# A change to a kernel

A Trainium2 kernel in Tile. Each change is traced through the code before it is run; then its result is given, and at the end why.

## The inputs

From the reference program:

~~~python
kernel_name = 'mk_adj_resnorm_d2_adj_512_bfedf4'
def setup_inputs(seed: int = 0):
    np.random.seed(seed)
    _w = jnp.asarray
    def _rec_inputs():
        import jax
        import jax.numpy as jnp
        _gk = jax.random.key(seed)
        x = -0.0003929 + 0.9999 * jax.random.normal(jax.random.fold_in(_gk, 1), (64, 256, 512), jnp.float32)
        _a = jax.random.bernoulli(jax.random.fold_in(_gk, 2), 0.125, (64, 256, 256))
        _a = jnp.logical_or(_a, jnp.swapaxes(_a, -1, -2))
        _a = jnp.logical_or(_a, jnp.eye(256, dtype=bool))
        _af = _a.astype(jnp.float32)
        _af = _af * jax.random.uniform(jax.random.fold_in(_gk, 3), (64, 256, 256), jnp.float32, 0.05, 1)
        adj = _af
        _nm = jnp.ones((64, 256), dtype=bool)
        nodemask = jnp.where(_nm, 1.0, 0.0).astype(jnp.float32)
        return x, adj, nodemask
    x, adj, nodemask = _rec_inputs()
    def _L0_gnn_setup():
        import jax, jax.numpy as jnp
        import numpy as np
        EPS = 1e-06
        key = jax.random.key(seed)
        k1, k2, k3 = jax.random.split(key, 3)
        B, N, F, O = (8, 4096, 512, 512)
        x = jax.random.normal(k1, (B, N, F), dtype=jnp.float32)
        adj = jax.random.uniform(k2, (B, N, N), dtype=jnp.float32)
        W = jax.random.normal(k3, (O, 2 * F), dtype=jnp.float32) * (1.0 / np.sqrt(2 * F))
        return {'x': x, 'adj': adj, 'W': W}
    _L0_gnn_all = _L0_gnn_setup()
    _L0_gnn_in = {k: v for k, v in _L0_gnn_all.items() if k in ('W', )}
    del _L0_gnn_all
    def _L1_gnn_setup():
        import jax, jax.numpy as jnp
        import numpy as np
        B, N, IN_DIM, ATT_DIM = (2, 8192, 512, 512)
        key = jax.random.key(seed)
        k1, k2, k3, k4 = jax.random.split(key, 4)
        X = jax.random.normal(k1, (B, N, IN_DIM), dtype=jnp.float32)
        adj = jax.random.uniform(k2, (B, N, N), dtype=jnp.float32)
        mask = jnp.ones((B, N), dtype=jnp.float32)
        Wqk = jax.random.normal(k3, (IN_DIM, 2 * ATT_DIM), dtype=jnp.float32) / np.sqrt(IN_DIM)
        Wv = jax.random.normal(k4, (IN_DIM, IN_DIM), dtype=jnp.float32) / np.sqrt(IN_DIM)
        return {'X': X, 'adj': adj, 'mask': mask, 'Wqk': Wqk, 'Wv': Wv}
    _L1_gnn_all = _L1_gnn_setup()
    _L1_gnn_in = {k: v for k, v in _L1_gnn_all.items() if k in ('Wqk', 'Wv', )}
    del _L1_gnn_all
    return {
        "x": x,
        "adj": adj,
        "nodemask": nodemask,
        "L0_gnn_W": _L0_gnn_in["W"],
        "L1_gnn_Wqk": _L1_gnn_in["Wqk"],
        "L1_gnn_Wv": _L1_gnn_in["Wv"],
    }
~~~

## The kernel

This version passes the check below.

~~~python
from contextlib import ExitStack
import concourse.bass as bass
import concourse.tile as tile
from concourse import mybir
from concourse._compat import with_exitstack
from concourse.masks import make_identity
F32 = mybir.dt.float32
AF = mybir.ActivationFunctionType
OP = mybir.AluOpType
AX = mybir.AxisListType
P = 128
G = 4
DEG_EPS = 1e-6
LN_EPS = 1e-5
@with_exitstack
def resnorm_kernel(
    ctx: ExitStack,
    tc: tile.TileContext,
    x: bass.AP,
    x_t: bass.AP,
    adj: bass.AP,
    adj_t: bass.AP,
    mask_t: bass.AP,
    w_t: bass.AP,
    wqk_t: bass.AP,
    wv: bass.AP,
    out: bass.AP,
):
    nc = tc.nc
    B, N, F = x.shape
    A = wqk_t.shape[0] // 2
    NT, NF, NA = N // P, F // P, A // P
    inv_scale = 1.0 / float(A) ** 0.5
    const = ctx.enter_context(tc.tile_pool(name="const", bufs=1))
    pool = ctx.enter_context(tc.tile_pool(name="pool", bufs=2))
    small = ctx.enter_context(tc.tile_pool(name="small", bufs=4))
    ps_mm = ctx.enter_context(tc.tile_pool(name="ps_mm", bufs=6, space=bass.MemoryType.PSUM))
    ps_tp = ctx.enter_context(tc.tile_pool(name="ps_tp", bufs=2, space=bass.MemoryType.PSUM))
    xs, adjs, rows, xTs, adjms, rdegs, x1s, x1Ts, scores, probs = ({} for _ in range(10))
    def load(g):
        xTs[g] = pool.tile([P, NF, N], F32, name="xT", bufs=3)
        nc.sync.dma_start(xTs[g], x_t[g].rearrange("(c p) n -> p c n", p=P))
        adjs[g] = pool.tile([P, NT, N], F32, name="adj", bufs=4)
        nc.sync.dma_start(adjs[g], adj_t[g].rearrange("(t p) i -> p t i", p=P))
        rows[g] = pool.tile([P, NT, N], F32, name="rows", bufs=3)
        nc.sync.dma_start(rows[g], adj[g].rearrange("(t p) j -> p t j", p=P))
        xs[g] = pool.tile([P, NT, F], F32, name="x", bufs=3)
        nc.sync.dma_start(xs[g], x[g].rearrange("(t p) f -> p t f", p=P))
    load(0)
    w_sb = const.tile([P, 2 * NF, F], F32, name="w_sb")
    for h in (1, 0):
        nc.scalar.dma_start(
            w_sb[:, h * NF:(h + 1) * NF, :],
            w_t[h * F:(h + 1) * F, :].rearrange("(c p) o -> p c o", p=P),
        )
    mask_sb = const.tile([P, NT, B], F32, name="mask_sb")
    nc.sync.dma_start(mask_sb, mask_t)
    load(1)
    wv_sb = const.tile([P, NF, F], F32, name="wv_sb")
    nc.gpsimd.dma_start(wv_sb, wv.rearrange("(c p) o -> p c o", p=P))
    ident = const.tile([P, P], F32, name="ident")
    make_identity(nc, ident)
    eps = const.tile([P, 1], F32, name="eps")
    nc.vector.memset(eps, LN_EPS)
    m_sb = const.tile([P, NF, F], F32, name="m_sb")
    def make_m():
        wqk = const.tile([P, 2 * NA, F], F32, name="wqk")
        nc.scalar.dma_start(wqk, wqk_t.rearrange("(a p) f -> p a f", p=P))
        for c in range(NF):
            ps = ps_mm.tile([P, F], F32, name="mm")
            for a in range(NA):
                nc.tensor.matmul(ps, wqk[:, a, c * P:(c + 1) * P], wqk[:, NA + a, :],
                                 start=(a == 0), stop=(a == NA - 1))
            nc.scalar.copy(m_sb[:, c, :], ps)
    def transpose_rows(src, dst):
        for t in range(NT):
            ps = ps_tp.tile([P, NF, P], F32, name="tp")
            for c in range(NF):
                nc.tensor.transpose(ps[:, c, :], src[:, t, c * P:(c + 1) * P], ident)
            nc.scalar.copy(dst[:, :, t * P:(t + 1) * P], ps)
    def project(xT, t, w, c0=0):
        ps = ps_mm.tile([P, F], F32, name="mm")
        for c in range(NF):
            nc.tensor.matmul(ps, xT[:, c, t * P:(t + 1) * P], w[:, c0 + c, :], start=(c == 0), stop=(c == NF - 1))
        return ps
    def aggregate(a, rows, t):
        ps = ps_mm.tile([P, F], F32, name="mm")
        for j in range(NT):
            nc.tensor.matmul(ps, a[:, j, t * P:(t + 1) * P], rows[:, j, :],
                             start=(j == 0), stop=(j == NT - 1))
        return ps
    def layer_norm(src, dst):
        mv = small.tile([P, NT, 2], F32, name="mv")
        for t in range(NT):
            st = small.tile([P, 6], F32, name="st")
            nc.vector.bn_stats(st, src[:, t, :])
            nc.vector.bn_aggr(mv[:, t, :], st)
        rstd = small.tile([P, NT], F32, name="rstd")
        nc.scalar.activation(rstd, mv[:, :, 1], AF.Sqrt, bias=eps)
        nc.vector.reciprocal(rstd, rstd)
        for t in range(NT):
            nc.vector.tensor_scalar(dst[:, t, :], src[:, t, :], mv[:, t, 0:1], rstd[:, t:t + 1],
                                    op0=OP.subtract, op1=OP.mult)
    def prepare(g):
        deg = small.tile([P, NT], F32, name="deg")
        r = rows.pop(g)
        for t in range(NT):
            nc.scalar.activation(r[:, t, :], r[:, t, :], AF.Copy, accum_out=deg[:, t:t + 1])
        rdegs[g] = small.tile([P, NT], F32, name="rdeg")
        nc.vector.tensor_scalar(rdegs[g], deg, DEG_EPS, None, op0=OP.max)
        nc.vector.reciprocal(rdegs[g], rdegs[g])
        adjms[g] = pool.tile([P, NT, N], F32, name="adjm", bufs=3)
        for j in range(NT):
            nc.gpsimd.tensor_scalar(adjms[g][:, j, :], adjs[g][:, j, :], mask_sb[:, j, g:g + 1], None,
                                    op0=OP.mult)
    def layer0(g):
        xT = xTs.pop(g)
        y = pool.tile([P, NT, F], F32, name="y")
        for t in range(NT):
            nc.scalar.copy(y[:, t, :], project(xT, t, w_sb, NF))
        own = pool.tile([P, NT, F], F32, name="own")
        for t in range(NT):
            nc.scalar.copy(own[:, t, :], project(xT, t, w_sb))
        adj, rdeg, xg = adjs.pop(g), rdegs.pop(g), xs.pop(g)
        for t in range(NT):
            z = aggregate(adj, y, t)
            nc.vector.scalar_tensor_tensor(own[:, t, :], z, rdeg[:, t:t + 1], own[:, t, :],
                                           op0=OP.mult, op1=OP.add)
            nc.vector.scalar_tensor_tensor(own[:, t, :], own[:, t, :], 0.0, xg[:, t, :],
                                           op0=OP.max, op1=OP.add)
        x1s[g] = pool.tile([P, NT, F], F32, name="x1", bufs=G + 3)
        layer_norm(own, x1s[g])
    def score(g):
        if g % G == 0:
            scores[g // G] = small.tile([P, NT, G], F32, name="scores", bufs=2)
        w = scores[g // G]
        x1 = x1s[g]
        agg = pool.tile([P, NT, F], F32, name="agg")
        adjm = adjms.pop(g)
        for t in range(NT):
            nc.scalar.copy(agg[:, t, :], aggregate(adjm, x1, t))
        x1Ts[g] = pool.tile([P, NF, N], F32, name="x1T", bufs=G + 2)
        transpose_rows(x1, x1Ts[g])
        for t in range(NT):
            q = project(x1Ts[g], t, m_sb)
            nc.vector.scalar_tensor_tensor(agg[:, t, :], q, 1.0, agg[:, t, :], op0=OP.mult, op1=OP.mult,
                                           accum_out=w[:, t, g % G:g % G + 1])
    def softmax_rows(k):
        w = scores.pop(k)
        nc.vector.scalar_tensor_tensor(w, w, inv_scale, mask_sb[:, :, k * G:(k + 1) * G],
                                       op0=OP.mult, op1=OP.mult)
        wr = ps_tp.tile([G, NT, P], F32, name="tp")
        for t in range(NT):
            nc.tensor.transpose(wr[:, t, :], w[:, t, :], ident)
        top = small.tile([G, 1], F32, name="top")
        nc.vector.reduce_max(top, wr.rearrange("g t p -> g (t p)"), axis=AX.X)
        nc.vector.tensor_scalar(top, top, -1.0, None, op0=OP.mult)
        e = small.tile([G, NT, P], F32, name="e", bufs=2)
        total = small.tile([G, 1], F32, name="total")
        nc.scalar.activation(e, wr, AF.Exp, bias=top, accum_out=total)
        nc.vector.reciprocal(total, total)
        nc.vector.tensor_scalar(e, e, total, None, op0=OP.mult)
        return e
    def softmax_cols(k, e):
        ps = ps_tp.tile([P, NT, G], F32, name="tp")
        for t in range(NT):
            nc.tensor.transpose(ps[:, t, :], e[:, t, :], ident[:G, :G])
        probs[k] = small.tile([P, NT, G], F32, name="probs", bufs=2)
        nc.vector.tensor_copy(probs[k], ps)
    def finish(g):
        x1, x1T, p = x1s.pop(g), x1Ts.pop(g), probs[g // G]
        o = pool.tile([P, NT, F], F32, name="o", bufs=3)
        for t in range(NT):
            v = project(x1T, t, wv_sb)
            nc.vector.scalar_tensor_tensor(o[:, t, :], v, p[:, t, g % G:g % G + 1], x1[:, t, :],
                                           op0=OP.mult, op1=OP.add)
        layer_norm(o, o)
        nc.gpsimd.dma_start(out[g].rearrange("(t p) f -> p t f", p=P), o)
    prepare(0)
    for i in range(B + G + 1):
        if i + 2 < B:
            load(i + 2)
        if i + 1 < B:
            prepare(i + 1)
        if i < B:
            layer0(i)
        if i == 0:
            make_m()
        k, at = divmod(i - G - 1, G)
        e = softmax_rows(k) if at == 0 and 0 <= k < B // G else None
        if 0 <= i - 1 < B:
            score(i - 1)
        if e is not None:
            softmax_cols(k, e)
        if 0 <= i - 1 - G < B:
            finish(i - 1 - G)
def kernel(x, adj, nodemask, L0_gnn_W, L1_gnn_Wqk, L1_gnn_Wv):
    import numpy as np
    import concourse.bacc as bacc
    from concourse.bass_utils import run_bass_kernel_spmd
    B, N, F = x.shape
    nc = bacc.Bacc("TRN2", target_bir_lowering=False, num_devices=1)
    given = {
        "x": np.ascontiguousarray(x),
        "x_t": np.ascontiguousarray(np.transpose(x, (0, 2, 1))),
        "adj": np.ascontiguousarray(adj),
        "adj_t": np.ascontiguousarray(np.transpose(adj, (0, 2, 1))),
        "mask_t": np.ascontiguousarray(np.transpose(np.reshape(nodemask, (B, N // P, P)), (2, 1, 0))),
        "w_t": np.ascontiguousarray(np.transpose(L0_gnn_W)),
        "wqk_t": np.ascontiguousarray(np.transpose(L1_gnn_Wqk)),
        "wv": np.ascontiguousarray(L1_gnn_Wv),
    }
    args = [nc.dram_tensor(n, a.shape, mybir.dt.from_np(a.dtype), kind="ExternalInput").ap()
            for n, a in given.items()]
    args.append(nc.dram_tensor("out", (B, N, F), F32, kind="ExternalOutput").ap())
    with tile.TileContext(nc) as tc:
        resnorm_kernel(tc, *args)
    r = run_bass_kernel_spmd(nc, [given], core_ids=[0])
    return r.results[0]["out"]
~~~

## The check

Each version is built for the chip and then run in the instruction-level simulator with its race detector on. The run must end, and the outputs must be finite and agree with the reference within bounds. A version can fail by a data race, a semaphore race, a deadlock, NaN or inf, wrong values, a read of memory that it has not written, or a refusal by the build. The simulator fills memory that was never written with NaN and refuses most reads of bytes that still belong to an earlier tile. Tile gives a tile its slot at its first write; tiles of one tag take their slots in the order in which the code first writes them, while other ready work may be reordered; a deadlock over slots is found when the kernel is built.

## Change 1, to the kernel above

~~~diff
--- before.py
+++ after.py
@@ -1,3 +1,4 @@
+from collections import deque
 from contextlib import ExitStack
 import concourse.bass as bass
 import concourse.tile as tile
@@ -5,13 +6,15 @@
 from concourse._compat import with_exitstack
 from concourse.masks import make_identity
 F32 = mybir.dt.float32
+BF16 = mybir.dt.bfloat16
 AF = mybir.ActivationFunctionType
 OP = mybir.AluOpType
 AX = mybir.AxisListType
 P = 128
-G = 4
+Q = 32
 DEG_EPS = 1e-6
 LN_EPS = 1e-5
+A11, A12, S1, S2, S3, S4, A21, A22 = range(8)
 @with_exitstack
 def resnorm_kernel(
     ctx: ExitStack,
@@ -30,182 +33,535 @@
     B, N, F = x.shape
     A = wqk_t.shape[0] // 2
     NT, NF, NA = N // P, F // P, A // P
+    H, HF = NF // 2, F // 2
+    NP = B // 2
+    assert NT == 2 and NF == 4 and B % 2 == 0
     inv_scale = 1.0 / float(A) ** 0.5
+    nc.scalar.preload_act_table_set("natural_log_exp_and_others")
     const = ctx.enter_context(tc.tile_pool(name="const", bufs=1))
-    pool = ctx.enter_context(tc.tile_pool(name="pool", bufs=2))
+    pool = ctx.enter_context(tc.tile_pool(name="pool", bufs=1))
     small = ctx.enter_context(tc.tile_pool(name="small", bufs=4))
-    ps_mm = ctx.enter_context(tc.tile_pool(name="ps_mm", bufs=6, space=bass.MemoryType.PSUM))
-    ps_tp = ctx.enter_context(tc.tile_pool(name="ps_tp", bufs=2, space=bass.MemoryType.PSUM))
-    xs, adjs, rows, xTs, adjms, rdegs, x1s, x1Ts, scores, probs = ({} for _ in range(10))
-    def load(g):
-        xTs[g] = pool.tile([P, NF, N], F32, name="xT", bufs=3)
-        nc.sync.dma_start(xTs[g], x_t[g].rearrange("(c p) n -> p c n", p=P))
-        adjs[g] = pool.tile([P, NT, N], F32, name="adj", bufs=4)
-        nc.sync.dma_start(adjs[g], adj_t[g].rearrange("(t p) i -> p t i", p=P))
-        rows[g] = pool.tile([P, NT, N], F32, name="rows", bufs=3)
-        nc.sync.dma_start(rows[g], adj[g].rearrange("(t p) j -> p t j", p=P))
-        xs[g] = pool.tile([P, NT, F], F32, name="x", bufs=3)
-        nc.sync.dma_start(xs[g], x[g].rearrange("(t p) f -> p t f", p=P))
-    load(0)
-    w_sb = const.tile([P, 2 * NF, F], F32, name="w_sb")
-    for h in (1, 0):
-        nc.scalar.dma_start(
-            w_sb[:, h * NF:(h + 1) * NF, :],
-            w_t[h * F:(h + 1) * F, :].rearrange("(c p) o -> p c o", p=P),
-        )
-    mask_sb = const.tile([P, NT, B], F32, name="mask_sb")
-    nc.sync.dma_start(mask_sb, mask_t)
-    load(1)
-    wv_sb = const.tile([P, NF, F], F32, name="wv_sb")
-    nc.gpsimd.dma_start(wv_sb, wv.rearrange("(c p) o -> p c o", p=P))
+    psum = ctx.enter_context(tc.tile_pool(name="psum", bufs=1, space=bass.MemoryType.PSUM))
+    dram = ctx.enter_context(tc.tile_pool(name="dram", bufs=2, space=bass.MemoryType.DRAM))
+    banks = [psum.tile([P, 2, F], F32, name=f"bank{k}") for k in range(4)]
+    (adjs, rows, xs, Xs, inner0, rdegs, sumsA, sumsM, owns, ys, zs, aggs, vs, x1Ts, inner1, scores, columns,
+     rows_w, probs) = ({} for _ in range(19))
+    late_work, spare = deque(), [0.0]
+    def tick(us):
+        spare[0] = min(spare[0] + us, 1.5)
+        while late_work and spare[0] > 0.0:
+            cost, work = late_work.popleft()
+            spare[0] -= cost
+            work()
+    def flush():
+        while late_work:
+            late_work.popleft()[1]()
+    def soon(us=0.7):
+        spare[0] -= us
+    def run(order, **units):
+        for name in order.split():
+            units[name].pop(0)()
+    queued = [None]
+    def mm(ps, a, b, start=False):
+        i = nc.tensor.matmul(ps, a, b, start=start, stop=True, skip_group_check=True)
+        tc.keep_in_program_order(i)
+        queued[0] = i.ins
+    def first(out, in_):
+        return tc.keep_in_program_order(nc.sync.dma_start(out, in_))
+    dma = [first]
+    def load_adj(j):
+        adjs[j] = pool.tile([P, 2, NT, N], F32, name="adj", bufs=2)
+        for k in range(2):
+            dma[0](adjs[j][:, k], adj_t[2 * j + k].rearrange("(t p) i -> p t i", p=P))
+    def load_rows(j):
+        rows[j] = pool.tile([P, 2, NT, N], F32, name="rows")
+        for k in range(2):
+            dma[0](rows[j][:, k], adj[2 * j + k].rearrange("(t p) j -> p t j", p=P))
+    def load_x(j):
+        xs[j] = pool.tile([P, 2, NT, F], F32, name="x")
+        for k in range(2):
+            dma[0](xs[j][:, k], x[2 * j + k].rearrange("(t p) f -> p t f", p=P))
+    def tiles_of(X, k, t):
+        return X[:, k, (A11 if t == 0 else A21):(A12 if t == 0 else A22) + 1].rearrange(
+            "p h e n -> p (h e) n")
+    def load_xT(j):
+        Xs[j] = pool.tile([P, 2, 8, H, P], F32, name="xT")
+        for k in range(2):
+            src = x_t[2 * j + k].rearrange("(c p) (t n) -> t p c n", p=P, t=NT)
+            for t in range(NT):
+                dma[0](tiles_of(Xs[j], k, t), src[t])
+    w0 = const.tile([P, 2 * NF, F], F32, name="w0")
+    w1 = const.tile([P, 2 * NF, F], F32, name="w1")
+    setup = ExitStack()
+    sp = setup.enter_context(tc.tile_pool(name="setup", bufs=1))
+    wqk = sp.tile([P, 2 * NA, F], F32, name="wqk")
+    for a in range(NA):
+        src = wqk_t.rearrange("(h a p) f -> a p h f", p=P, h=2)[a]
+        first(wqk.rearrange("p (h a) f -> a p h f", h=2)[a], src)
+    w0_of = w_t.rearrange("(k h p) o -> k p h o", p=P, h=H)
+    for k in (0, 2):
+        first(w0[:, k * H:(k + 1) * H, :], w0_of[k])
+    load_xT(0)
+    for k in (3, 1):
+        first(w0[:, k * H:(k + 1) * H, :], w0_of[k])
+    load_adj(0)
+    load_rows(0)
+    load_x(0)
+    mask_sb = const.tile([P, B, NT], F32, name="mask_sb")
+    first(mask_sb, mask_t)
+    first(w1[:, NF:, :], wv.rearrange("(c p) o -> p c o", p=P))
+    dma[0] = nc.sync.dma_start
     ident = const.tile([P, P], F32, name="ident")
     make_identity(nc, ident)
     eps = const.tile([P, 1], F32, name="eps")
     nc.vector.memset(eps, LN_EPS)
-    m_sb = const.tile([P, NF, F], F32, name="m_sb")
-    def make_m():
-        wqk = const.tile([P, 2 * NA, F], F32, name="wqk")
-        nc.scalar.dma_start(wqk, wqk_t.rearrange("(a p) f -> p a f", p=P))
-        for c in range(NF):
-            ps = ps_mm.tile([P, F], F32, name="mm")
-            for a in range(NA):
-                nc.tensor.matmul(ps, wqk[:, a, c * P:(c + 1) * P], wqk[:, NA + a, :],
-                                 start=(a == 0), stop=(a == NA - 1))
-            nc.scalar.copy(m_sb[:, c, :], ps)
-    def transpose_rows(src, dst):
+    wide = [const.tile([P, Q], F32, name=f"wide{k}") for k in (0, 1)]
+    for w in wide:
+        nc.vector.memset(w, 0.0)
+    ones = const.tile([1, P], BF16, name="ones")
+    nc.vector.memset(ones, 1.0)
+    def fill(pair):
+        for k in range(2):
+            mm(pair[:, k].rearrange("p (a n) -> p a n", n=P), ones,
+               ones[:, None, :].to_broadcast([1, F // P, P]), start=True)
+    for pair in banks:
+        fill(pair)
+    def weight_product(c, ps):
+        def unit(a):
+            def go():
+                mm(ps, wqk[:, a, c * P:(c + 1) * P], wqk[:, NA + a, :], start=(a == 0))
+                if a == NA - 1:
+                    nc.scalar.copy(w1[:, c, :], ps)
+                tick(0.85)
+            return go
+        return [unit(a) for a in range(NA)]
+    def weight_sums(w, name):
+        b11, b21, b12, b22 = (w[:, k * H:(k + 1) * H, :] for k in range(4))
+        t1, t2, t4 = (const.tile([P, H, F], F32, name=f"{name}{k}") for k in (1, 2, 4))
+        it = const.tile([P, 3, 3, HF], F32, name=f"{name}i")
+        sides = {"B22": b22, "T2": t2, "T3": b12, "T4": t4}
+        nc.vector.tensor_sub(t1, b12, b11)
+        nc.vector.tensor_sub(t2, b22, t1)
+        nc.vector.tensor_sub(b12, b22, b12)
+        nc.vector.tensor_sub(t4, b21, t2)
+        both = w[:, :NF, :].rearrange("p (h e) f -> p h e f", h=2)
+        for b, k in ((both, slice(0, 2)), (t1[:, None], slice(2, 3))):
+            c11, c12, c21, c22 = (b[:, :, e, h * HF:(h + 1) * HF] for e in range(2) for h in range(2))
+            i1, i2, i4 = (it[:, r, k] for r in range(3))
+            nc.vector.tensor_sub(i1, c12, c11)
+            nc.vector.tensor_sub(i2, c22, i1)
+            nc.vector.tensor_sub(c12, c22, c12)
+            nc.vector.tensor_sub(i4, c21, i2)
+        for n, (p, b) in enumerate((("P1", b11), ("P2", b21), ("P5", t1))):
+            sides[p] = {"B11": b[:, 0, :HF], "B21": b[:, 1, :HF], "B22": b[:, 1, HF:], "T3": b[:, 0, HF:],
+                        "T1": it[:, 0, n], "T2": it[:, 1, n], "T4": it[:, 2, n]}
+        return sides
+    def outer_sums(X, eng, ks=slice(0, 2)):
+        a = lambda s: X[:, ks, s]
+        eng.tensor_add(a(S1), a(A21), a(A22))
+        eng.tensor_sub(a(S2), a(S1), a(A11))
+        eng.tensor_sub(a(S3), a(A11), a(A21))
+        eng.tensor_sub(a(S4), a(A12), a(S2))
+    def inner_sums(X, name, eng):
+        i = pool.tile([P, 4, 3, P], F32, name=name)
+        a11, a12, a21, a22 = (X[:, k, A11:S1 + 1, e] for k in range(2) for e in range(2))
+        eng.tensor_add(i[:, 0], a21, a22)
+        eng.tensor_sub(i[:, 1], i[:, 0], a11)
+        eng.tensor_sub(i[:, 2], a11, a21)
+        eng.tensor_sub(i[:, 3], a12, i[:, 1])
+        return i
+    def adj_sums(j):
+        a, s = adjs[j], pool.tile([P, 4, 2, P], F32, name="sa", bufs=2)
+        a11, a21, a12, a22 = (a[:, :, t, h * P:(h + 1) * P] for t in range(2) for h in range(2))
+        nc.gpsimd.tensor_add(s[:, 0], a21, a22)
+        nc.gpsimd.tensor_sub(s[:, 1], s[:, 0], a11)
+        nc.gpsimd.tensor_sub(s[:, 2], a11, a21)
+        nc.gpsimd.tensor_sub(s[:, 3], a12, s[:, 1])
+        return {"A11": a11, "A12": a12, "A22": a22, "S1": s[:, 0], "S2": s[:, 1], "S3": s[:, 2], "S4": s[:, 3]}
+    def mask_adj(j):
+        for k in range(2):
+            for t in range(NT):
+                nc.scalar.activation(adjs[j][:, k, t], adjs[j][:, k, t], AF.Copy,
+                                     scale=mask_sb[:, 2 * j + k, t:t + 1])
+    def degrees(j):
+        deg = small.tile([P, 2, NT], F32, name="deg")
+        r = rows.pop(j)
+        for k in range(2):
+            for t in range(NT):
+                nc.scalar.activation(r[:, k, t], r[:, k, t], AF.Copy, accum_out=deg[:, k, t:t + 1])
+        rdegs[j] = small.tile([P, 2, NT], F32, name="rdeg")
+        nc.vector.tensor_scalar(rdegs[j], deg, DEG_EPS, None, op0=OP.max)
+        nc.vector.reciprocal(rdegs[j], rdegs[j])
+    def inner(p, n, X, I, sides, w, q, done=None):
+        b = sides[p]
+        s = lambda r: I[:, r, n]
+        lo, hi = w[:, :HF], w[:, HF:]
+        fifth = small.tile([P, HF], F32, name="fifth", bufs=2)
+        def first_two():
+            mm(hi, s(0), b["T1"], start=True)
+            mm(lo, X[:, 0, n, 0], b["B11"])
+            nc.scalar.copy(q[:, 0, :HF], lo)
+            tick(0.85)
+        def second():
+            mm(lo, s(1), b["T2"])
+            nc.scalar.copy(q[:, 0, HF:], lo)
+            tick(0.43)
+        def third():
+            mm(lo, s(2), b["T3"])
+            nc.scalar.copy(q[:, 1].rearrange("p (h f) -> p h f", h=2),
+                           lo[:, None, :].to_broadcast([P, 2, HF]))
+            nc.scalar.copy(fifth, hi)
+            mm(q[:, 0, :HF], X[:, 0, n, 1], b["B21"])
+            tick(0.85)
+        def last_two():
+            mm(q[:, 1, :HF], X[:, 1, n, 1], b["T4"])
+            mm(q[:, 0, HF:], s(3), b["B22"])
+            nc.vector.tensor_add(q[:, :, HF:], q[:, :, HF:], fifth[:, None, :].to_broadcast([P, 2, HF]))
+            soon()
+            if done:
+                done()
+            tick(0.85)
+        return [first_two, second, third, last_two]
+    def outer(ps, k, X, slot, b, done=None):
+        def unit(e):
+            def go():
+                mm(ps[:, k], X[:, k, slot, e], b[:, e])
+                if e == H - 1 and done:
+                    done(k)
+                tick(0.85)
+            return go
+        return [unit(e) for e in range(H)]
+    def sums_T(val):
+        b11, b12, b21, b22 = (val[:, :, t, h * HF:(h + 1) * HF] for t in range(NT) for h in range(2))
+        tv = pool.tile([P, 4, 2, HF], F32, name="tv")
+        t1, t2, t3, t4 = (tv[:, r] for r in range(4))
+        nc.vector.tensor_sub(t1, b12, b11)
+        nc.vector.tensor_sub(t2, b22, t1)
+        nc.vector.tensor_sub(t3, b22, b12)
+        nc.vector.tensor_sub(t4, b21, t2)
+        soon(4.0)
+        return {"B11": b11, "B21": b21, "B22": b22, "T1": t1, "T2": t2, "T3": t3, "T4": t4}
+    def gather(a, w, dst, u, p5, p2):
+        r11, r12, r21, r22 = (dst[:, :, t, h * HF:(h + 1) * HF] for t in range(NT) for h in range(2))
+        def twice(ps, s, b, start=True):
+            for k in range(2):
+                mm(ps[:, k * HF:(k + 1) * HF], a[s][:, k], w[b][:, k], start=start and k == 0)
+        def of(ps):
+            return ps.rearrange("p (k f) -> p k f", k=2)
+        def u1():
+            twice(u, "A11", "B11")
+            nc.scalar.copy(r11, of(u))
+            tick(0.85)
+        def g2():
+            twice(p2, "A12", "B21")
+            nc.vector.tensor_add(r11, of(p2), r11)
+            soon()
+            tick(0.85)
+        def g5():
+            twice(p5, "S1", "T1")
+            tick(0.85)
+        def u2():
+            twice(u, "S2", "T2", start=False)
+            nc.scalar.copy(r12, of(u))
+            tick(0.85)
+        def u3():
+            twice(u, "S3", "T3", start=False)
+            nc.scalar.copy(r22, of(u))
+            nc.vector.tensor_add(r22, of(p5), r22)
+            soon()
+            tick(0.85)
+        def g3():
+            twice(p5, "S4", "B22", start=False)
+            nc.vector.tensor_add(r12, of(p5), r12)
+            soon()
+            tick(0.85)
+        def u4():
+            twice(u, "A22", "T4", start=False)
+            nc.scalar.copy(r21, of(u))
+            tick(0.85)
+        return dict(a=[u1], b=[g2], c=[g5], d=[u2], e=[u3], f=[g3], g=[u4])
+    def layer_norm(src, mv, n):
+        def stats(t):
+            st = small.tile([P, 6], F32, name="st")
+            nc.vector.bn_stats(st, src[:, t])
+            nc.vector.bn_aggr(mv[:, t], st)
+        def scale():
+            rstd = small.tile([P, n], F32, name="rstd")
+            nc.scalar.activation(rstd, mv[:, :, 1], AF.Ln, bias=eps)
+            nc.scalar.activation(rstd, rstd, AF.Exp, scale=-0.5)
+            shift = small.tile([P, n], F32, name="shift")
+            nc.vector.scalar_tensor_tensor(shift, mv[:, :, 0], -1.0, rstd, op0=OP.mult, op1=OP.mult)
+            for t in range(n):
+                nc.scalar.activation(src[:, t], src[:, t], AF.Identity, bias=shift[:, t:t + 1],
+                                     scale=rstd[:, t:t + 1])
+        return [(0.8, lambda t=t: stats(t)) for t in range(n)], [(0.2, scale)]
+    def norm0(j):
+        own, z, rdeg = owns[j], zs.pop(j), rdegs.pop(j)
+        x1Ts[j] = pool.tile([P, 2, 8, H, P], F32, name="x1T")
+        work = []
+        def combine(k, t):
+            o = own[:, k, t]
+            nc.vector.scalar_tensor_tensor(o, z[:, k, t], rdeg[:, k, t:t + 1], o, op0=OP.mult, op1=OP.add)
+            nc.vector.scalar_tensor_tensor(o, o, 0.0, xs[j][:, k, t], op0=OP.max, op1=OP.add)
+        for k in range(2):
+            mv = small.tile([P, NT, 2], F32, name="mv")
+            stats, scale = layer_norm(own[:, k], mv, NT)
+            for t in range(NT):
+                work += [(1.5, lambda k=k, t=t: combine(k, t)), stats[t]]
+            work += scale
+        if j < NP - 1:
+            turns = [(1.4, lambda k=k: transpose_rows(own[:, k], x1Ts[j], k)) for k in range(2)]
+            work = work[:6] + turns[:1] + work[6:] + turns[1:]
+        late_work.extend(work)
+    def transpose_rows(src, X, k):
+        sq = pool.tile([P, P // Q, NF, NT, Q], F32, name="sq")
         for t in range(NT):
-            ps = ps_tp.tile([P, NF, P], F32, name="tp")
+            nc.vector.transpose(sq[:, :, :, t, :].rearrange("p b c q -> p c b q"), src[:, t, :])
+        for a in range(P // Q):
+            for b in range(P // Q):
+                for t in range(NT):
+                    nc.sync.dma_start(tiles_of(X, k, t)[b * Q:(b + 1) * Q, :, a * Q:(a + 1) * Q],
+                                      sq[a * Q:(a + 1) * Q, b, :, t])
+    def scale_scores(j, to):
+        nc.vector.scalar_tensor_tensor(to, scores.pop(j), inv_scale, mask_sb[:, 2 * j:2 * j + 2, :],
+                                       op0=OP.mult, op1=OP.mult)
+    def send_scores(j):
+        w = columns[j] = wide[j % 2]
+        scale_scores(j, w[:, :2 * NT].rearrange("p (k t) -> p k t", k=2))
+        turned = small.tile([P, Q], F32, name="turned", bufs=2)
+        nc.vector.transpose(turned, w)
+        soon(0.4)
+        d = dram.tile([2 * NT, P], F32, name="d")
+        for a in range(P // Q):
+            nc.sync.dma_start(d[:, a * Q:(a + 1) * Q], turned[a * Q:a * Q + 2 * NT, :])
+        row = rows_w[j] = small.tile([P, 2, N], F32, name="row", bufs=1)
+        nc.sync.dma_start(row, d.rearrange("(k t) p -> k (t p)", k=2).partition_broadcast(P))
+    def softmax(j):
+        w, row = columns.pop(j), rows_w.pop(j)
+        top = small.tile([P, 2], F32, name="top")
+        nc.vector.reduce_max(top, row, axis=AX.X, negate=True)
+        total = small.tile([P, 2], F32, name="total")
+        p = probs[j] = small.tile([P, 2, NT], F32, name="probs", bufs=2)
+        for k in range(2):
+            nc.scalar.activation(row[:, k], row[:, k], AF.Exp, bias=top[:, k:k + 1],
+                                 accum_out=total[:, k:k + 1])
+            nc.scalar.activation(p[:, k], w[:, k * NT:(k + 1) * NT], AF.Exp, bias=top[:, k:k + 1])
+        nc.vector.reciprocal(total, total)
+        nc.vector.tensor_tensor(p, p, total[:, :, None].to_broadcast([P, 2, NT]), op=OP.mult)
+    def finish(j):
+        v, x1 = vs[j], owns.pop(j)
+        work = []
+        def add(k, t):
+            nc.vector.scalar_tensor_tensor(v[:, k, t], v[:, k, t], probs[j][:, k, t:t + 1], x1[:, k, t],
+                                           op0=OP.mult, op1=OP.add)
+        def store(k):
+            nc.sync.dma_start(out[2 * j + k].rearrange("(t p) f -> p t f", p=P), v[:, k])
+        for k in range(2):
+            mv = small.tile([P, NT, 2], F32, name="mv")
+            stats, scale = layer_norm(v[:, k], mv, NT)
+            for t in range(NT):
+                work += [(0.7, lambda k=k, t=t: add(k, t)), stats[t]]
+            work += scale + [(0.0, lambda k=k: store(k))]
+        late_work.extend(work)
+    def turn_last(X, x1, k, ps):
+        for t in range(NT):
             for c in range(NF):
-                nc.tensor.transpose(ps[:, c, :], src[:, t, c * P:(c + 1) * P], ident)
-            nc.scalar.copy(dst[:, :, t * P:(t + 1) * P], ps)
-    def project(xT, t, w, c0=0):
-        ps = ps_mm.tile([P, F], F32, name="mm")
-        for c in range(NF):
-            nc.tensor.matmul(ps, xT[:, c, t * P:(t + 1) * P], w[:, c0 + c, :], start=(c == 0), stop=(c == NF - 1))
-        return ps
-    def aggregate(a, rows, t):
-        ps = ps_mm.tile([P, F], F32, name="mm")
-        for j in range(NT):
-            nc.tensor.matmul(ps, a[:, j, t * P:(t + 1) * P], rows[:, j, :],
-                             start=(j == 0), stop=(j == NT - 1))
-        return ps
-    def layer_norm(src, dst):
-        mv = small.tile([P, NT, 2], F32, name="mv")
+                tc.keep_in_program_order(
+                    nc.tensor.transpose(ps[:, t, c * P:(c + 1) * P], x1[:, k, t, c * P:(c + 1) * P], ident))
+            copy = nc.scalar.copy if t else nc.vector.tensor_copy
+            copy(tiles_of(X, k, t), ps[:, t].rearrange("p (c n) -> p c n", c=NF))
+    def softmax_last(j, k, w, ps):
+        wr = ps[:1, 0, :N]
         for t in range(NT):
-            st = small.tile([P, 6], F32, name="st")
-            nc.vector.bn_stats(st, src[:, t, :])
-            nc.vector.bn_aggr(mv[:, t, :], st)
-        rstd = small.tile([P, NT], F32, name="rstd")
-        nc.scalar.activation(rstd, mv[:, :, 1], AF.Sqrt, bias=eps)
-        nc.vector.reciprocal(rstd, rstd)
-        for t in range(NT):
-            nc.vector.tensor_scalar(dst[:, t, :], src[:, t, :], mv[:, t, 0:1], rstd[:, t:t + 1],
-                                    op0=OP.subtract, op1=OP.mult)
-    def prepare(g):
-        deg = small.tile([P, NT], F32, name="deg")
-        r = rows.pop(g)
-        for t in range(NT):
-            nc.scalar.activation(r[:, t, :], r[:, t, :], AF.Copy, accum_out=deg[:, t:t + 1])
-        rdegs[g] = small.tile([P, NT], F32, name="rdeg")
-        nc.vector.tensor_scalar(rdegs[g], deg, DEG_EPS, None, op0=OP.max)
-        nc.vector.reciprocal(rdegs[g], rdegs[g])
-        adjms[g] = pool.tile([P, NT, N], F32, name="adjm", bufs=3)
-        for j in range(NT):
-            nc.gpsimd.tensor_scalar(adjms[g][:, j, :], adjs[g][:, j, :], mask_sb[:, j, g:g + 1], None,
-                                    op0=OP.mult)
-    def layer0(g):
-        xT = xTs.pop(g)
-        y = pool.tile([P, NT, F], F32, name="y")
-        for t in range(NT):
-            nc.scalar.copy(y[:, t, :], project(xT, t, w_sb, NF))
-        own = pool.tile([P, NT, F], F32, name="own")
-        for t in range(NT):
-            nc.scalar.copy(own[:, t, :], project(xT, t, w_sb))
-        adj, rdeg, xg = adjs.pop(g), rdegs.pop(g), xs.pop(g)
-        for t in range(NT):
-            z = aggregate(adj, y, t)
-            nc.vector.scalar_tensor_tensor(own[:, t, :], z, rdeg[:, t:t + 1], own[:, t, :],
-                                           op0=OP.mult, op1=OP.add)
-            nc.vector.scalar_tensor_tensor(own[:, t, :], own[:, t, :], 0.0, xg[:, t, :],
-                                           op0=OP.max, op1=OP.add)
-        x1s[g] = pool.tile([P, NT, F], F32, name="x1", bufs=G + 3)
-        layer_norm(own, x1s[g])
-    def score(g):
-        if g % G == 0:
-            scores[g // G] = small.tile([P, NT, G], F32, name="scores", bufs=2)
-        w = scores[g // G]
-        x1 = x1s[g]
-        agg = pool.tile([P, NT, F], F32, name="agg")
-        adjm = adjms.pop(g)
-        for t in range(NT):
-            nc.scalar.copy(agg[:, t, :], aggregate(adjm, x1, t))
-        x1Ts[g] = pool.tile([P, NF, N], F32, name="x1T", bufs=G + 2)
-        transpose_rows(x1, x1Ts[g])
-        for t in range(NT):
-            q = project(x1Ts[g], t, m_sb)
-            nc.vector.scalar_tensor_tensor(agg[:, t, :], q, 1.0, agg[:, t, :], op0=OP.mult, op1=OP.mult,
-                                           accum_out=w[:, t, g % G:g % G + 1])
-    def softmax_rows(k):
-        w = scores.pop(k)
-        nc.vector.scalar_tensor_tensor(w, w, inv_scale, mask_sb[:, :, k * G:(k + 1) * G],
-                                       op0=OP.mult, op1=OP.mult)
-        wr = ps_tp.tile([G, NT, P], F32, name="tp")
-        for t in range(NT):
-            nc.tensor.transpose(wr[:, t, :], w[:, t, :], ident)
-        top = small.tile([G, 1], F32, name="top")
-        nc.vector.reduce_max(top, wr.rearrange("g t p -> g (t p)"), axis=AX.X)
-        nc.vector.tensor_scalar(top, top, -1.0, None, op0=OP.mult)
-        e = small.tile([G, NT, P], F32, name="e", bufs=2)
-        total = small.tile([G, 1], F32, name="total")
+            tc.keep_in_program_order(nc.tensor.transpose(wr[:, t * P:(t + 1) * P], w[:, k, t:t + 1], ident))
+        top = small.tile([1, 1], F32, name="top1", bufs=2)
+        nc.vector.reduce_max(top, wr, axis=AX.X, negate=True)
+        e = small.tile([P, HF], F32, name="fifth", bufs=2)[:1]
+        total = small.tile([1, 1], F32, name="total1", bufs=2)
         nc.scalar.activation(e, wr, AF.Exp, bias=top, accum_out=total)
         nc.vector.reciprocal(total, total)
         nc.vector.tensor_scalar(e, e, total, None, op0=OP.mult)
-        return e
-    def softmax_cols(k, e):
-        ps = ps_tp.tile([P, NT, G], F32, name="tp")
         for t in range(NT):
-            nc.tensor.transpose(ps[:, t, :], e[:, t, :], ident[:G, :G])
-        probs[k] = small.tile([P, NT, G], F32, name="probs", bufs=2)
-        nc.vector.tensor_copy(probs[k], ps)
-    def finish(g):
-        x1, x1T, p = x1s.pop(g), x1Ts.pop(g), probs[g // G]
-        o = pool.tile([P, NT, F], F32, name="o", bufs=3)
-        for t in range(NT):
-            v = project(x1T, t, wv_sb)
-            nc.vector.scalar_tensor_tensor(o[:, t, :], v, p[:, t, g % G:g % G + 1], x1[:, t, :],
-                                           op0=OP.mult, op1=OP.add)
-        layer_norm(o, o)
-        nc.gpsimd.dma_start(out[g].rearrange("(t p) f -> p t f", p=P), o)
-    prepare(0)
-    for i in range(B + G + 1):
-        if i + 2 < B:
-            load(i + 2)
-        if i + 1 < B:
-            prepare(i + 1)
-        if i < B:
-            layer0(i)
-        if i == 0:
-            make_m()
-        k, at = divmod(i - G - 1, G)
-        e = softmax_rows(k) if at == 0 and 0 <= k < B // G else None
-        if 0 <= i - 1 < B:
-            score(i - 1)
-        if e is not None:
-            softmax_cols(k, e)
-        if 0 <= i - 1 - G < B:
-            finish(i - 1 - G)
+            tc.keep_in_program_order(
+                nc.tensor.transpose(ps[:, 1, t:t + 1], e[:, t * P:(t + 1) * P], ident[:1, :1]))
+        nc.vector.tensor_copy(probs[j][:, k], ps[:, 1, :NT])
+    def layer0(j, o, u, y):
+        own, yt = owns[j], ys[j]
+        def after_p1():
+            for k in range(2):
+                nc.scalar.copy(own[:, k, 0], u[:, k])
+        def after_p2():
+            for k in range(2):
+                nc.vector.tensor_add(own[:, k, 0], o[:, k], own[:, k, 0])
+                soon()
+        def after_p6(k):
+            nc.scalar.copy(yt[:, k, 0], u[:, k])
+        def after_p7(k):
+            nc.scalar.copy(yt[:, k, 1], u[:, k])
+            nc.vector.tensor_add(yt[:, k, 1], y[:, k], yt[:, k, 1])
+            soon()
+        def after_p4(k):
+            nc.scalar.copy(own[:, k, 1], u[:, k])
+        def after_p3(k):
+            nc.vector.tensor_add(yt[:, k, 0], y[:, k], yt[:, k, 0])
+            soon()
+        return after_p1, after_p2, after_p3, after_p4, None, after_p6, after_p7
+    def layer1(j, q, o, u, y):
+        v, agg = vs[j], aggs[j]
+        sc = scores[j] = small.tile([P, 2, NT], F32, name="scores", bufs=3)
+        def dot(a, k, t):
+            nc.vector.scalar_tensor_tensor(a, a, 1.0, agg[:, k, t], op0=OP.mult, op1=OP.mult,
+                                           accum_out=sc[:, k, t:t + 1])
+            soon()
+        def after_p1():
+            for k in range(2):
+                nc.scalar.copy(q[:, k], u[:, k])
+        def after_p2():
+            for k in range(2):
+                nc.vector.tensor_add(q[:, k], o[:, k], q[:, k])
+                soon()
+        def after_p6(k):
+            nc.scalar.copy(v[:, k, 0], u[:, k])
+        def after_p7(k):
+            nc.scalar.copy(v[:, k, 1], u[:, k])
+            nc.vector.tensor_add(v[:, k, 1], y[:, k], v[:, k, 1])
+            soon()
+        def after_agg():
+            for k in range(2):
+                dot(q[:, k], k, 0)
+        def after_p4(k):
+            dot(u[:, k], k, 1)
+        def after_p3(k):
+            nc.vector.tensor_add(v[:, k, 0], y[:, k], v[:, k, 0])
+            soon()
+        return after_p1, after_p2, after_p3, after_p4, after_agg, after_p6, after_p7
+    def pairs(ps, X, slot, b, done):
+        return outer(ps, 0, X, slot, b, done) + outer(ps, 1, X, slot, b, done)
+    wp = banks[2]
+    run("m m m m n n n n", m=weight_product(0, wp[:, 0]), n=weight_product(1, wp[:, 1]))
+    W0 = weight_sums(w0, "t0_")
+    outer_sums(Xs[0], nc.vector)
+    inner0[0] = inner_sums(Xs[0], "i0", nc.gpsimd)
+    sumsA[0] = adj_sums(0)
+    degrees(0)
+    W1 = None
+    pu, py, pf, pw = banks
+    open1 = None
+    late = None
+    for j in range(NP):
+        last_vector = None
+        if j == 1:
+            setup.close()
+            late = ctx.enter_context(tc.tile_pool(name="late", bufs=1))
+            W1 = weight_sums(w1, "t1_")
+        X, I = Xs[j], inner0.pop(j)
+        owns[j] = pool.tile([P, 2, NT, F], F32, name="own", bufs=3)
+        if j > 0:
+            load_adj(j)
+            sumsA[j] = adj_sums(j)
+        u, y, o = pf, pu, py
+        if open1:
+            p4, p3 = open1
+        elif j == 0:
+            p4, p3 = weight_product(2, py[:, 0]), weight_product(3, py[:, 1])
+        else:
+            p4, p3 = [lambda: None] * 4, [lambda: None] * 4
+        ys[j] = pool.tile([P, 2, NT, F], F32, name="y")
+        a1, a2, a3, a4, _, a6, a7 = layer0(j, o, u, y)
+        run("i f i f f i f i", i=inner("P1", A11, X, I, W0, pw[:, 0], u, a1), f=p4)
+        if j > 1:
+            send_scores(j - 2)
+        run("i f i f f i f i", i=inner("P5", S1, X, I, W0, pw[:, 1], y), f=p3)
+        if j > 0:
+            flush()
+            load_x(j)
+            outer_sums(x1Ts[j - 1], nc.vector)
+            inner1[j - 1] = inner_sums(x1Ts[j - 1], "i1", nc.gpsimd)
+        if j > 1:
+            late_work.append((1.2, lambda g=j - 2: softmax(g)))
+            finish(j - 2)
+        run("i f i f f i f i", i=inner("P2", A12, X, I, W0, pw[:, 0], o, a2),
+            f=pairs(u, X, S2, W0["T2"], a6))
+        run("a a a a b b c c c c b b", a=pairs(u, X, S3, W0["T3"], a7), b=pairs(u, X, A22, W0["T4"], a4),
+            c=pairs(y, X, S4, W0["B22"], a3))
+        T = sums_T(ys[j])
+        if j + 1 < NP:
+            load_xT(j + 1)
+            load_rows(j + 1)
+        zs[j] = pool.tile([P, 2, NT, F], F32, name="z")
+        g = gather(sumsA.pop(j), T, zs[j], pw[:, 1], pw[:, 0], o[:, 0])
+        if j == 0:
+            run("a b c d e f g", **g)
+        else:
+            u2, o2, y2 = pf, pu, py
+            Y, J = x1Ts.pop(j - 1), inner1.pop(j - 1)
+            vs[j - 1] = late.tile([P, 2, NT, F], F32, name="v")
+            aggs[j - 1] = late.tile([P, 2, NT, F], F32, name="agg")
+            b1, b2, b3, b4, b5, b6, b7 = layer1(j - 1, ys[j][:, :, 0], o2, u2, y2)
+            p2 = inner("P2", A12, Y, J, W1, o[:, 0], o2, b2)
+            run("i a i b i c i d k e k f k g k", i=inner("P1", A11, Y, J, W1, o[:, 1], u2, b1), k=p2, **g)
+        flush()
+        norm0(j)
+        mask_adj(j)
+        sumsM[j] = adj_sums(j)
+        if j + 1 < NP:
+            outer_sums(Xs[j + 1], nc.gpsimd)
+            inner0[j + 1] = inner_sums(Xs[j + 1], "i0", nc.gpsimd)
+            degrees(j + 1)
+        if j > 0:
+            run("h h h h", h=pairs(u2, Y, S2, W1["T2"], b6))
+            T = sums_T(owns[j - 1])
+            g = gather(sumsM.pop(j - 1), T, aggs[j - 1], pw[:, 0], pu[:, 1], pu[:, 0])
+            run("i a i b i c i d h h e h h f g", i=inner("P5", S1, Y, J, W1, pw[:, 1], y2),
+                h=pairs(u2, Y, S3, W1["T3"], b7), **g)
+            b5()
+            open1 = pairs(u2, Y, A22, W1["T4"], b4), pairs(y2, Y, S4, W1["B22"], b3)
+            pu, pf = pf, pu
+    j = NP - 1
+    X = x1Ts[j]
+    run("f f f f f f f f", f=open1[0] + open1[1])
+    send_scores(j - 1)
+    flush()
+    T = sums_T(owns[j])
+    for k in range(2):
+        turn_last(X, owns[j], k, (pf, pw)[k])
+        outer_sums(X, nc.vector, slice(k, k + 1))
+    I = inner_sums(X, "i1", nc.gpsimd)
+    softmax(j - 1)
+    finish(j - 1)
+    for pair in (pf, pw):
+        fill(pair)
+    u, o, y = pf, pu, py
+    vs[j] = late.tile([P, 2, NT, F], F32, name="v")
+    aggs[j] = late.tile([P, 2, NT, F], F32, name="agg")
+    q = pool.tile([P, 2, NT, F], F32, name="y")[:, :, 0]
+    b1, b2, b3, b4, b5, b6, b7 = layer1(j, q, o, u, y)
+    g = gather(sumsM.pop(j), T, aggs[j], pw[:, 0], o[:, 1], o[:, 0])
+    run("i a i b i c i d e f g", i=inner("P1", A11, X, I, W1, pw[:, 1], u, b1), **g)
+    run("i h i h i h i h", i=inner("P2", A12, X, I, W1, pw[:, 0], o, b2), h=pairs(u, X, S2, W1["T2"], b6))
+    run("i h i h i h i h", i=inner("P5", S1, X, I, W1, pw[:, 1], y), h=pairs(u, X, S3, W1["T3"], b7))
+    b5()
+    run("h h h h", h=pairs(u, X, A22, W1["T4"], b4))
+    w = small.tile([P, 2, NT], F32, name="w", bufs=1)
+    scale_scores(j, w)
+    run("h h h h", h=pairs(y, X, S4, W1["B22"], b3))
+    probs[j] = small.tile([P, 2, NT], F32, name="probs", bufs=2)
+    for k in range(2):
+        softmax_last(j, k, w, (pw, pu)[k])
+    finish(j)
+    flush()
 def kernel(x, adj, nodemask, L0_gnn_W, L1_gnn_Wqk, L1_gnn_Wv):
     import numpy as np
     import concourse.bacc as bacc
     from concourse.bass_utils import run_bass_kernel_spmd
     B, N, F = x.shape
-    nc = bacc.Bacc("TRN2", target_bir_lowering=False, num_devices=1)
+    nc = bacc.Bacc("TRN2", target_bir_lowering=False, num_devices=1, dynamic_dma_scratch_size=1024)
     given = {
         "x": np.ascontiguousarray(x),
         "x_t": np.ascontiguousarray(np.transpose(x, (0, 2, 1))),
         "adj": np.ascontiguousarray(adj),
         "adj_t": np.ascontiguousarray(np.transpose(adj, (0, 2, 1))),
-        "mask_t": np.ascontiguousarray(np.transpose(np.reshape(nodemask, (B, N // P, P)), (2, 1, 0))),
+        "mask_t": np.ascontiguousarray(np.transpose(np.reshape(nodemask, (B, N // P, P)), (2, 0, 1))),
         "w_t": np.ascontiguousarray(np.transpose(L0_gnn_W)),
         "wqk_t": np.ascontiguousarray(np.transpose(L1_gnn_Wqk)),
         "wv": np.ascontiguousarray(L1_gnn_Wv),
~~~

### Trace

1. Hunks in order.
 - Header: adds `deque`, `BF16`, `Q = 32` and slot numbers `A11..A22`; `G` goes.
 - Pools: `pool` at bufs=1, four PSUM tiles `bank0..3` of [128,2,512] F32, a DRAM pool, a `setup` pool later replaced by `late`.
 - Loads work on pairs of graphs (NP = 32), all through `nc.sync`.
 - Matmuls become a two-level Winograd product (`inner`, `outer`, `gather`) that accumulates without `start`.
 - `late_work` defers vector and scalar work.
 - Softmax goes through `wide`, a 32x32 transpose and a DRAM tile; the last pair uses PE transposes.
 - Host: `mask_t` order becomes (2,0,1); `dynamic_dma_scratch_size=1024`.

2. Does SBUF fit? In bytes per partition:
 - const: w0 and w1 32768, two sets of t tiles 2·(12288+9216) = 43008, mask 512, ident 512, wide 256, ones 256, eps 32: 77344.
 - pool: adj 8192, rows 4096, x 8192, xT 16384, sa 8192, i0 and i1 12288, tv 8192, x1T 16384, own 24576, y 8192, z 8192, sq 4096: 126976.
 - setup (wqk) 16384, or late (v, agg) 16384.
 - small: eight four-buffer tags 1024, fifth 2048, row 2048, turned 256, scores 96, others about 224: 5696.
 The total is 226400. The Trainium skill's SBUF page gives 224 KiB active less the DMA scratch; with 1024 bytes of scratch about 228,200 remain. It fits by about 1,800 bytes. PSUM: four tiles of two banks is exactly eight.

3. Are the block formulas right? `outer_sums` gives S1=A21+A22, S2=S1-A11, S3=A11-A21, S4=A12-S2. `weight_sums` gives T1=B12-B11, T2=B22-T1, T3=B22-B12 in place after T1 and T2, T4=B21-T2 (sign flipped, so P4 is added). In `layer0`, u holds P1, then U2 after S2·T2, U3 after S3·T3, then U3+P4 for own row 1; y holds P5, then P5+P3. `yt[:,k,1]` = U3+P5 is read before the `c` units add P3, because the `a` units come first. All four outputs agree with Winograd.

4. Inner level: the block rows are the two graphs (`X[:, k, A11:S1 + 1, e]`). `lo` runs P1, U2, U3; `q[:,0,:HF]` is P1 plus A12·B21; `q[:,1,:HF]` is U3 plus A22·T4; both right halves get `fifth` = P5, the first also S4·B22. Correct. The in-place inner T3 overwrites c12 of B11, B21 and T1 after the outer T2 and T4 were formed, and those blocks are thereafter read only by `inner`.

5. Do accumulations onto ScalarE-written `q` add? The skill's PSUM page says ScalarE writes leave the bits alone, so they must be set already. `fill` writes 512 columns of every bank with `start=True`. Each later start clears one bank: in `inner`, `hi` restarts it and `lo`, with its bits clear, overwrites and sets; in `twice`, the k=0 half starts and the k=1 half overwrites. Every bank is again fully set before it serves as `q`. The tail's transposes into `pf` and `pw` are followed by `fill(pair)` for exactly those two. `pu` and `py` were last fully written by outer products. Closed.

6. Bank rotation, j=2 after the swap: open1 holds u2 (now `pu`) and y2 (`py`). P1 writes `pf` with w `pw[:,0]`, while p4 accumulates into `pu`; P5 then takes `pu` only after the dots read it, with p3 in `py`; P2 takes `py` after `after_p3`. In the mixed run, `b` uses `o[:,0]` before the first `k` restarts that bank. Accesses are to common tiles, so they are ordered by tracking.

7. Does scratch clobber live data? `T` keeps views of `ys[j]`, and layer 1 uses `ys[j][:, :, 0]` as q. `after_p1` writes it in the fourth `i`, after `a` has read B11; B21 and B22 lie in t=1. The order string closes this.

8. Slots. own has 3: in trip j, pairs j, j-1 and j-2 live; j-3 was finished and flushed in trip j-1. sa has 2: A1 takes A0's slot, M1 takes A1's after the gather, M0 is read at the end of trip 1. v: `finish(j-2)` is flushed before `after_p6` of pair j-1 writes.

9. x1T has one slot, and `transpose_rows` for pair j may be emitted while open1 still has to read x1T[j-1] in trip j+1. Can this deadlock? The PE needs x1T[j] only after p3, since `outer_sums(x1Ts[j - 1], ...)` follows the P5 run and the flush. The second turn's `sq` also waits, through the DMAs, for p3. Were VectorE tied to code order, its dots could stand behind that transpose. Only `mm`, the last PE transposes and the `first` DMAs are kept in program order, however; other ready work may pass. No dependency cycle remains, though this is the tightest place.

10. Tail: v[31] needs v[30] released, while `finish(j - 1)` is spread by `tick`. Pair 30's remaining work needs DMA, VectorE and ScalarE, not later matmuls, so `after_p6` waits without a cycle.

11. Transposes: `sq[a*32+i,b,c,t,q]` = src[a*32+q, c*128+b*32+i]; the DMA places it at partition b*32+i, column a*32+q. Right. The out view is [p,c,b,q] against an input [p,512]; element order agrees, but whether the builder accepts the two shapes is not shown. `d[c, a*32+i]` equals w[a*32+i, c], giving (k t) rows. Unused `wide` columns are zeroed.

12. Engines: vector adds take at most one PSUM input; GpSimd sees only SBUF; PSUM writes are F32. The skill's ScalarE page says the preloaded set holds both exp and ln. The layer norm now uses exp(-0.5·ln(var+eps)), equal to the reciprocal root. `mask_t` (P,B,NT) agrees with `mask_sb[:, 2 * j + k, t:t + 1]`. Extra rounding from two fp32 Winograd levels should be small.

13. No fault follows from the printed lines. The riskiest access is the single x1T slot, closed by the first need of x1T[j] standing after p3; the next risks are the unseen builder calls (`keep_in_program_order`, `reduce_max(..., negate=True)`, the transpose shape). The forecast is a pass, with deadlock the likeliest alternative.

Verdict before the run: it passes the check (chance of passing: 79 in 100).

### Result

The version passed the check.

## Why change 1 passed

A near version read memory that it had not written, or went out of bounds:

~~~text
RuntimeError: Attempt to read data for sbuf tensor x1T_290 (id: 36) accessed memory that's uninitialized
~~~

From that version to this one:

~~~diff
--- before.py
+++ after.py
@@ -54,4 +54,7 @@
             spare[0] -= cost
             work()
+    def flush():
+        while late_work:
+            late_work.popleft()[1]()
     def soon(us=0.7):
         spare[0] -= us
@@ -471,4 +474,5 @@
         run("i f i f f i f i", i=inner("P5", S1, X, I, W0, pw[:, 1], y), f=p3)
         if j > 0:
+            flush()
             load_x(j)
             outer_sums(x1Ts[j - 1], nc.vector)
@@ -497,4 +501,5 @@
             p2 = inner("P2", A12, Y, J, W1, o[:, 0], o2, b2)
             run("i a i b i c i d k e k f k g k", i=inner("P1", A11, Y, J, W1, o[:, 1], u2, b1), k=p2, **g)
+        flush()
         norm0(j)
         mask_adj(j)
@@ -517,6 +522,5 @@
     run("f f f f f f f f", f=open1[0] + open1[1])
     send_scores(j - 1)
-    while late_work:
-        late_work.popleft()[1]()
+    flush()
     T = sums_T(owns[j])
     for k in range(2):
@@ -546,6 +550,5 @@
         softmax_last(j, k, w, (pw, pu)[k])
     finish(j)
-    while late_work:
-        late_work.popleft()[1]()
+    flush()
 def kernel(x, adj, nodemask, L0_gnn_W, L1_gnn_Wqk, L1_gnn_Wv):
     import numpy as np
~~~

The most fragile place is `outer_sums(x1Ts[j - 1], nc.vector)` in trip j. The tile's A blocks are filled only by `transpose_rows`, which `norm0(j - 1)` merely queues in `late_work`; Python calls it when `tick` can pay. Tile orders a read after writes already issued in the code, so a writer called later protects nothing. That rule follows from the code's order and the message.

In trip 1 the budget cannot suffice. `spare` starts at 1.5 at most. The P1 and P5 `inner` lists tick 2.98 each, the fillers are `lambda: None`, and two `soon()` calls take 1.4: at most 6.06. The first turn stands behind 6.3 of work, the second behind 11.0. Without `flush()` neither transpose has been issued when `outer_sums` is.

The near version lacks the `flush()` before `load_x(j)`, and its run stopped on uninitialized `x1T_290`; by the count above that is pair 0's tile, first read by `outer_sums`, though the message names neither pair nor instruction. That call drains the queue, so every turn precedes the sums; the other added call, before `norm0(j)`, comes after them. The simulator pass shows nothing about the chip.

The trace in hindsight. The forecast was right. Step 9 came nearest: it places `outer_sums(x1Ts[j - 1], ...)` after "the P5 run and the flush", but uses this to exclude a slot cycle and never asks whether the queue would be empty without that call. Step 8 likewise credits a flush for own and v only. Recounted, step 2's 226400 bytes and spare of about 1,800 hold, given that the scratch argument counts bytes per partition. The pass settles for this build the one-slot x1T doubt, the transpose shapes in step 11, and the builder calls listed in step 13. Steps 9 and 13 rested partly on the unprinted behaviour of `keep_in_program_order`.

To carry over. When a change queues tile writes as closures run by a cost budget, count the budget up to each reader in the first trip, and find the unconditional drain that puts the writer's call before the reader's.
